# A change to a kernel

A Trainium2 kernel in raw Bass for eight cores. Each change is traced through the code before it is run; then its result is given, and at the end why.

## The inputs

The reference program's inputs, by name, type and shape, before any split over the cores:

~~~text
L0_attn_hidden_states: float32 [2, 1024, 256]
L0_attn_Wq: float32 [256, 256]
L0_attn_Wk: float32 [256, 64]
L0_attn_Wv: float32 [256, 64]
L0_attn_Wo: float32 [256, 256]
L0_ffn_w1: float32 [704, 256]
L0_ffn_w2: float32 [704, 256]
L0_ffn_w3: float32 [256, 704]
L1_attn_wq: float32 [2048, 256]
L1_attn_wk: float32 [512, 256]
L1_attn_wv: float32 [512, 256]
L1_attn_wo: float32 [256, 2048]
L1_ffn_w1: float32 [1024, 256]
L1_ffn_b1: float32 [1024]
L1_ffn_w2: float32 [256, 1024]
L1_ffn_b2: float32 [256]
~~~

## The kernel

This version passes the check below. Parts that the changes do not touch are left out, as marked.

~~~python
from contextlib import ExitStack
import numpy as np
import concourse.bass as bass
from concourse import mybir
F32 = mybir.dt.float32
F16 = mybir.dt.float16
U32 = mybir.dt.uint32
ALU = mybir.AluOpType
ACT = mybir.ActivationFunctionType
AX = mybir.AxisListType
CORES = 8
P = 128
B, S, DM = 2, 1024, 256
CPR = CORES // B
OWN = S // CPR
WIN = 32
SO = WIN + OWN
ROWS = (P, P, WIN)
COL0 = (WIN, WIN + P, 0)
NT = len(ROWS)
ORDER = (0, 2, 1)
NOWN = OWN // P
GROUPS = ((0, WIN + P), (WIN + P, SO))
GTILES = ((0, 2), (1,))
NG = len(GROUPS)
GN = GROUPS[0][1]
NK = S // P
KC = DM // P
EPS = 1e-5
BANK = 512
H0, KV0, D0 = 16, 4, 16
G0 = H0 // KV0
HD0 = H0 + KV0
QKV0 = (H0 + 2 * KV0) * D0
QD = 32
GQC = [G0 * (b - a) for a, b in GROUPS]
KV_ORDER = (0, 2, 1, 3)
PAIRS = H0 // 2
MT = [(g, j, i) for g in range(NG) for j in KV_ORDER for i in range(GQC[g] // P)]
NH = GQC[0] // P
GJ = [(g, j) for g in range(NG) for j in KV_ORDER]
NST = len(GJ) * NK
QTILES = -(-SO // P)
TW = 4 * D0
TMAX = 2 * D0
F0 = 704
FC0 = [P] * (F0 // P) + [F0 % P]
NF0 = len(FC0)
H1, KV1, D1 = 32, 8, 64
G1 = H1 // KV1
QB = 32
NQB = P // QB
LQ = NQB * G1 * QB
NM = NQB * G1
GP1 = KV1 // 2
NU = NOWN * GP1
NR = KV1 * D1
F1 = 1024
NF1 = F1 // P
U_PIECES = 8
MASKED = -60000.0
PROJ = [(0, None), (2, None)] + [(0, u) for u in range(GP1)] + [(1, None)] + [(1, GP1 + u) for u in range(GP1)]
NPJ = len(PROJ)
def build(nc, x_in, cos0, sin0, cos1, sin1, ident, pick, mask, wqkv0, wo0, w1, w2, w3,
          wq1, wk1, wv1, wo1, f1w1, f1b1, f1w2, f1b2, out):
    ctx = ExitStack()
    with ctx:
        def sb(name, shape, dt=F32):
            return ctx.enter_context(nc.sbuf_tensor(name, shape, dt))
        def sem(name):
            return ctx.enter_context(nc.semaphore(name))
        psum = ctx.enter_context(nc.psum_tensor("psum", [P, 8, BANK], F32))
        def bank(i):
            return psum[:, i, :]
        def bank16(i):
            return psum[:, i, :].bitcast(F16)
        def shared(name, words):
            area = sb(name, [P, words])
            def part():
                at = [0]
                def cut(cols, dt=F32):
                    n = cols if dt == F32 else cols // 2
                    a = area[:, at[0]:at[0] + n]
                    at[0] += n
                    assert at[0] <= words, (name, at[0], words)
                    return a if dt == F32 else a.bitcast(dt)
                return cut
            return part
        id32 = sb("id32", [P, P])
        id16 = sb("id16", [P, P], F16)
        pick_s = sb("pick_s", [P, P])
        mask16 = sb("mask16", [P, 2, LQ], F16)
        c0 = sb("c0", [P, NK, 8])
        s0 = sb("s0", [P, NK, 8])
        c1 = sb("c1", [P, NT, 32])
        s1 = sb("s1", [P, NT, 2, 32])
        wqkv0_s = sb("wqkv0_s", [P, KC, QKV0])
# ... lines 98 to 113 left out
        NLN = NK + 2 * NT + NOWN
# ... lines 115 to 125 left out
        KT1 = sb("KT1", [P, GP1, SO])
        area0 = shared("area0", 3 * NK * DM)
        cut = area0()
        xk = cut(NK * DM).rearrange("p (t d) -> p t d", t=NK)
        xkn = cut(NK * DM).rearrange("p (t d) -> p t d", t=NK)
        xkT = cut(KC * S).rearrange("p (k s) -> p k s", k=KC)
        cut = area0()
        Vb = cut(NOWN * NQB * GP1 * P).rearrange("p (b g d) -> p b g d", b=NOWN * NQB, g=GP1)
        NFR = 4
        gate = cut(NFR * GN).rearrange("p (r n) -> p r n", r=NFR)
        hhi = cut(8 * SO, F16).rearrange("p (f n) -> p f n", f=8)
        area1 = shared("area1", 7936)
        cut = area1()
        QTf = cut(PAIRS * SO, F16)
        QT = [QTf[:, PAIRS * a:PAIRS * b].rearrange("p (i s) -> p i s", i=PAIRS) for a, b in GROUPS]
        KT = cut(KV0 // 2 * S, F16).rearrange("p (i s) -> p i s", i=KV0 // 2)
        V0 = cut(NK * KV0 * QD).rearrange("p (t g d) -> p t g d", t=NK, g=KV0)
        PR = 4
        prob0 = cut(PR * G0 * GN).rearrange("p (r n) -> p r n", r=PR)
        cut = area1()
        sT = cut(2 * LQ).rearrange("p (r n) -> p r n", r=2)
        sE = cut(2 * LQ).rearrange("p (r n) -> p r n", r=2)
        PT = cut(2 * LQ).rearrange("p (r n) -> p r n", r=2)
# ... lines 149 to 152 left out
        sboth = cut(2 * NM).rearrange("p (r n) -> p r n", r=2)
        osum = sb("osum", [P, GN])
        area3 = shared("area3", 3200)
        cut = area3()
        QR = 3
        qk32 = cut(QR * HD0 * D0).rearrange("p (r h d) -> p r h d", r=QR, h=HD0)
        ropeA = cut(HD0 * 8).rearrange("p (h d) -> p h d", h=HD0)
        ropeB = cut(HD0 * 8).rearrange("p (h d) -> p h d", h=HD0)
        T16 = cut(QR * HD0 * TW, F16).rearrange("p (r h d) -> p r h d", r=QR, h=HD0)
        cut = area3()
        hid = cut(NFR * GN).rearrange("p (r n) -> p r n", r=NFR)
        hlo = cut(8 * SO, F16).rearrange("p (f n) -> p f n", f=8)
        on = sb("on", [P, KV0, SO])
        mneg = sb("mneg", [P, len(MT) + 2 * NH], F16)
        warm = sb("warm", [P, BANK], F16)
        vals = sb("vals", [P, NT, NR])
        less16 = sb("less16", [P, 2 * KC * F1 // U_PIECES], F16)
        area2 = shared("area2", 2 * KC * F0 + NF0 * DM + 2 * KC * F1)
        cut = area2()
        raw1 = cut(KC * F0)
        raw2 = cut(KC * F0)
        raw3 = cut(NF0 * DM)
        raw4 = cut(KC * F1)
        raw5 = cut(NF1 * DM)
        cut = area2()
        rA = cut(2 * NR).rearrange("p (r n) -> p r n", r=2)
        rB = cut(2 * NR).rearrange("p (r n) -> p r n", r=2)
        rot = cut(2 * NR).rearrange("p (r n) -> p r n", r=2)
        QT1 = cut(2 * G1 * P).rearrange("p (r c s) -> p r c s", r=2, c=G1)
        xk_loaded = [sem(f"xk_loaded{i}") for i in range(4)]
        ident_loaded = sem("ident_loaded")
        loaded = sem("loaded")
        rawt_loaded = sem("rawt_loaded")
        rawu_loaded = sem("rawu_loaded")
        x_loaded = sem("x_loaded")
        wo0_zeroed = sem("wo0_zeroed")
        wo0_loaded = sem("wo0_loaded")
        l1_loaded = sem("l1_loaded")
        wo1_loaded = sem("wo1_loaded")
        x_stored = sem("x_stored")
        id16_done = sem("id16_done")
        wzero = sem("wzero")
        absdone = sem("absdone")
        ones_done = sem("ones_done")
        sum_ready = sem("sum_ready")
        thr_done = sem("thr_done")
        qstep = sem("qstep")
        less_done = sem("less_done")
        u_done = sem("u_done")
        warm_zeroed = sem("warm_zeroed")
        pad_filled = sem("pad_filled")
        prep = sem("prep")
        vb_zeroed = sem("vb_zeroed")
        stat_done = sem("stat_done")
        var_ready = sem("var_ready")
        eps_added = sem("eps_added")
        rstd_ready = sem("rstd_ready")
        xn_ready = sem("xn_ready")
        xn_moved = sem("xn_moved")
        xT_ready = sem("xT_ready")
        qkv_ready = sem("qkv_ready")
        v0_out = sem("v0_out")
        rope_mul = sem("rope_mul")
        rope_done = sem("rope_done")
        hi_done = sem("hi_done")
        lo_done = sem("lo_done")
        qa_ready = sem("qa_ready")
        qb_ready = sem("qb_ready")
        kT_ready = sem("kT_ready")
        qa_moved = sem("qa_moved")
        qb_moved = sem("qb_moved")
        kT_moved = sem("kT_moved")
        half_ready = sem("half_ready")
        half_done = sem("half_done")
        comb_done = sem("comb_done")
        max_ready = sem("max_ready")
        max_done = sem("max_done")
        mrow_ready = sem("mrow_ready")
        mrow_moved = sem("mrow_moved")
        st_ready = sem("st_ready")
        exp_done = sem("exp_done")
        pv_done = sem("pv_done")
        osum_done = sem("osum_done")
        den_ready = sem("den_ready")
        orec_done = sem("orec_done")
        o_done = sem("o_done")
        wo_ready = sem("wo_ready")
        xa_res = sem("xa_res")
        hi2_done = sem("hi2_done")
        lo2_done = sem("lo2_done")
        up_ready = sem("up_ready")
        gate_done = sem("gate_done")
        hid_done = sem("hid_done")
        hhi_done = sem("hhi_done")
        hlo_done = sem("hlo_done")
        down_ready = sem("down_ready")
        xb_res = sem("xb_res")
        b2_done = sem("b2_done")
        xd_res = sem("xd_res")
        wh_done = sem("wh_done")
        wl_done = sem("wl_done")
        xh_done = sem("xh_done")
        xo_moved = sem("xo_moved")
        pj_ready = sem("pj_ready")
        pj_read = sem("pj_read")
        pj_rot = sem("pj_rot")
        tr_ready = sem("tr_ready")
        tr_moved = sem("tr_moved")
        vp_ready = sem("vp_ready")
        vp_moved = sem("vp_moved")
        vb_placed = [sem(f"vb_placed{i}") for i in range(NT)]
        sc_ready = sem("sc_ready")
        sT_done = sem("sT_done")
        mx_done = sem("mx_done")
        mb_done = sem("mb_done")
        sub_done = sem("sub_done")
        ex_done = sem("ex_done")
        sm_done = sem("sm_done")
        sb_done = sem("sb_done")
        rc_done = sem("rc_done")
        nrm_done = sem("nrm_done")
        pT_done = sem("pT_done")
        pv1_ready = sem("pv1_ready")
        pv1_moved = sem("pv1_moved")
        op_done = sem("op_done")
        xc_res = sem("xc_res")
        block = ctx.enter_context(nc.Block())
        dve, act, pe, pool = nc.vector, nc.scalar, nc.tensor, nc.gpsimd
        MM = pe.matmul
        LN_ORDER = [(0, t) for t in range(NK)] + [(1, 0), (1, 2), (2, 0), (2, 2), (1, 1), (2, 1), (3, 0), (3, 1)]
        def ln_index(use, t):
            return LN_ORDER.index((use, t))
        def ln_stats(e, use, t):
            i = ln_index(use, t)
            rows = P if use == 0 else ROWS[t]
            src = xk[:, t, :] if use == 0 else x[0:rows, t, :]
            dve.bn_stats(stats[0:rows, i, :], src).then_inc(stat_done, 1)
            e.wait_ge(stat_done, i + 1)
            dve.bn_aggr(mv[0:rows, i, :], stats[0:rows, i, :]).then_inc(var_ready, 1)
        def ln_pow(e, use, t, n=1):
            i = ln_index(use, t)
            rows = P if use == 0 else ROWS[t]
            r = rstd[0:rows, i:i + n]
            e.wait_ge(var_ready, i + n)
            pool.tensor_scalar(r, mv[0:rows, i:i + n, 1], EPS, None, ALU.add).then_inc(eps_added, n)
            e.wait_ge(eps_added, i + n)
            pool.tensor_tensor(r, r, mhalf[0:rows, 0:n], ALU.pow).then_inc(rstd_ready, n)
        def ln_norm(e, use, t):
            i = ln_index(use, t)
            rows = P if use == 0 else ROWS[t]
            e.wait_ge(rstd_ready, i + 1)
            if use >= 2:
                e.wait_ge(xn_moved, ln_index(use - 1, t) + 1)
            src, dst = (xk[:, t, :], xkn[:, t, :]) if use == 0 else (x[0:rows, t, :], xn[0:rows, t, :])
            dve.tensor_scalar(dst, src, mv[0:rows, i, 0:1], rstd[0:rows, i:i + 1], ALU.subtract, ALU.mult).then_inc(xn_ready, 1)
        def ln_turn(e, use, t, dst):
            rows = P if use == 0 else ROWS[t]
            src = xkn[:, t, :] if use == 0 else xn[0:rows, t, :]
            e.wait_ge(xn_ready, ln_index(use, t) + 1)
            for k in range(KC):
                last = pe.transpose(dst[:, k, :], src[:, k * P:(k + 1) * P], id32[0:rows, 0:rows])
            last.then_inc(xn_moved, 1)
        SUM_BANK = 7
        THR_OPS = 4
        SB = KV0 * NK
        EARLY_SLOTS = (
            "half half half half half max max row max max max max row max max max out max max row max max max out "
            "max max row max max max max out row max max max ").split()
        LATE_SLOTS = (
            "row out max max max out max row max max max out max row out out ").split()
        SINGLE = {("row", 0): 6, ("row", 5): 4, ("out", 3): 0, ("out", 4): 4, ("row", 6): 3, ("out", 5): 3, ("row", 7): 0,
                  ("out", 6): 1, ("out", 7): 6}
        slots = []
        pair = 0
        counts = {"half": 0, "max": NH, "row": 0, "out": 0}
        for kind in EARLY_SLOTS + LATE_SLOTS:
            late = len(slots) >= len(EARLY_SLOTS)
            if (kind, counts[kind]) in SINGLE:
                b = SINGLE[kind, counts[kind]]
            else:
                b = 0 if late else pair
                pair = 2 - pair
            slots.append((kind, counts[kind], b))
            counts[kind] += 1
        def max_tiles(r):
            return [m for m in range(len(MT)) if MT[m][0:2] == GJ[r]]
        nth = [[s[0] for s in slots[:n + 1]].count(kind) for n, (kind, _, _) in enumerate(slots)]
        def emptied(n):
            kind = slots[n][0]
            signal = {"half": half_done, "max": max_done, "row": mrow_moved, "out": o_done}[kind]
            return signal, nth[n] + (NH if kind == "half" else 0)
        def last_use(b, before):
            return max(n for n in range(before) if slots[n][2] == b)
        def half_bank(i):
            return 7 if i % 2 else 5
        def query_pieces(u):
            for g, (a, b) in enumerate(GROUPS):
                lo, hi = max(a, u * P), min(b, (u + 1) * P)
                if lo < hi:
                    yield g, lo - a, hi - a, lo - u * P
        def exp_count(step, part=0):
            return 2 * step + part if step < SB else 2 * SB + step - SB
        def half_rows(j):
            return slice(TW * (j // 2), TW * (j // 2) + TW)
        def max_row(j):
            return slice(TW * (j // 2) + TMAX, TW * (j // 2) + TMAX + 1)
        def head_pairs(j, first=0, n=G0):
            return slice(G0 * (j % 2) + first, G0 * (j % 2) + first + n)
        def paired(area, u, h0, h1):
            return area[:, u % QR, h0:h1, :].rearrange("p (i e) (r d) -> p e i r d", e=2, r=4)
        def by_half(area, u, h0, h1):
            return area[:, u % QR, h0:h1, :].rearrange("p (e i) d -> p e i d", e=2)
        def score_bank(step, part=0):
            return 4 + (2 * step + part) % 3 if step < SB else 5 + (step - SB) % 2
        def group_size(step):
            a, b = GROUPS[GJ[step // NK][0]]
            return b - a
        WO_BANK = {0: 2, 2: 3, 1: 4}
        TURN_BANK = (3, 5)
        UP_BANKS = ((4, 2), (6, 7))
        DOWN_BANK = {0: 3, 2: 4, 1: 7}
        def up_index(layer, g, f):
            return NF0 * g + f if layer == 0 else 2 * NF0 + NF1 * g + f
        def columns(layer, g):
            return GROUPS[g] if layer == 0 else (COL0[g], COL0[g] + P)
        def split_high(e, layer, g):
            a, b = columns(layer, g)
            src = bank(TURN_BANK[g] if layer == 0 else 2)[:, 0:KC * (b - a)].rearrange("p (k s) -> p k s", k=KC)
            e.wait_ge(xn_moved, ln_index(1, GTILES[g][-1]) + 1 if layer == 0 else ln_index(3, g) + 1)
            act.copy(xhi[:, :, a:b], src).then_inc(hi2_done, 1)
        def split_low(e, layer, g):
            a, b = columns(layer, g)
            src = bank(TURN_BANK[g] if layer == 0 else 2)[:, 0:KC * (b - a)].rearrange("p (k s) -> p k s", k=KC)
            e.wait_ge(hi2_done, 2 * layer + g + 1)
            dve.tensor_tensor(xlo[:, :, a:b], src, xhi[:, :, a:b], ALU.subtract).then_inc(lo2_done, 1)
# ... lines 388 to 401 left out
        def up1_bank(g, f):
            return UP1_BANKS[(NF1 * g + f) % len(UP1_BANKS)]
        def minus_max(e, engine, u):
            e.wait_ge(mb_done, u + 1)
            if u >= 2:
                e.wait_ge(pT_done, u - 1)
            engine.tensor_tensor(sE[:, u % 2, :].rearrange("p (m c) -> p m c", c=QB),
                                 sT[:, u % 2, :].rearrange("p (m c) -> p m c", c=QB),
                                 mboth[:, u % 2, :].unsqueeze(2).to_broadcast([P, NM, QB]), ALU.subtract).then_inc(sub_done, 1)
        def normalise(e, engine, u):
            e.wait_ge(rc_done, u + 1)
            v = sE[:, u % 2, :].rearrange("p (m c) -> p m c", c=QB)
            engine.tensor_tensor(v, v, sboth[:, u % 2, :].unsqueeze(2).to_broadcast([P, NM, QB]), ALU.mult).then_inc(nrm_done, 1)
        V_ORDER = (0, 2, 1)
        VP = tuple((q, part, ev) for q in range(NQB) for part in range(2) for ev in range(2))
        def value_moves(i):
            t = V_ORDER[i]
            first = NQB * t if t < NOWN else -1
            return [(q, part, ev, first + q + part) for q, part, ev in VP
                    if q < ROWS[t] // QB and 0 <= first + q + part < NOWN * NQB]
        V_MOVES = [16 * len(value_moves(i)) for i in range(NT)]
        RAW_W = [wk1_s[:]] + [wq1_s[:, :, g * NR:(g + 1) * NR] for g in range(GP1)]
        RAW_W.insert(2, wv1_s[:])
        V_PIECE = 2
        def weight_piece(u):
            g = None if u is None else u % GP1
            return 0 if g is None else (1 if g == 0 else g + 2)
        def weight_halves(n):
            if n == 0:
                return halves0[:, :, 0, :], halves0[:, :, 1, :]
            both = RAW_W[n - 1].bitcast(F16)
            return both[:, :, 0:NR], both[:, :, NR:2 * NR]
        def weight_high(e, n):
            if n == 0:
                e.wait_ge(l1_loaded, 16 * 6)
            else:
                e.wait_ge(wl_done, n)
            act.copy(weight_halves(n)[0], RAW_W[n]).then_inc(wh_done, 1)
        def weight_low(e, n):
            e.wait_ge(wh_done, n + 1)
            high, low = weight_halves(n)
            pool.tensor_tensor(low, RAW_W[n], high, ALU.subtract).then_inc(wl_done, 1)
        @block.sync
        def _(e):
            def loads(signal, *pairs):
                for dst, src in pairs:
                    e.dma_start(dst, src).then_inc(signal, 16)
            for i in range(4):
                loads(xk_loaded[i], (xk[:, 2 * i:2 * i + 2, :],
                                     x_in[2 * i * P:2 * (i + 1) * P, :].rearrange("(t p) d -> p t d", p=P)))
            for i in range(4):
                e.wait_ge(xk_loaded[i], 16)
            e.wait_ge(loaded, 16 * 3)
            loads(rawt_loaded,
                  (raw1.rearrange("p (k f) -> p k f", k=KC), w1.rearrange("(k p) f -> p k f", p=P)),
                  (raw2.rearrange("p (k f) -> p k f", k=KC), w2.rearrange("(k p) f -> p k f", p=P)),
                  (raw3.rearrange("p (k f) -> p k f", f=DM)[:, 0:5, :], w3[0:640, :].rearrange("(k p) f -> p k f", p=P)),
                  (raw3[0:64, 5 * DM:], w3[640:704, :]))
            loads(rawu_loaded,
                  (raw4.rearrange("p (k f) -> p k f", k=KC), f1w1.rearrange("(k p) f -> p k f", p=P)),
                  (raw5.rearrange("p (k f) -> p k f", f=DM), f1w2.rearrange("(k p) f -> p k f", p=P)))
            loads(x_loaded, (pick_s[:], pick), (x[:, 0:NOWN, :], x_in[WIN:SO, :].rearrange("(t p) d -> p t d", p=P)),
                  (x[0:WIN, NOWN, :], x_in[0:WIN, :]))
            e.wait_ge(wo0_zeroed, 1)
            for h in range(G0):
                loads(wo0_loaded, (wo0_s[QD * h:QD * h + D0, :, :],
                                   wo0.rearrange("(j h d) f -> h d j f", h=G0, d=D0)[h]))
            loads(l1_loaded,
                  (mask16[:].rearrange("p a n -> p (a n)"), mask),
                  (c1[:].rearrange("p t c -> p (t c)"), cos1),
                  (s1[:].rearrange("p t a c -> p (t a c)"), sin1),
                  (wk1_s[:], wk1.rearrange("(k p) f -> p k f", p=P)),
                  (wq1_s[:], wq1.rearrange("(k p) f -> p k f", p=P)),
                  (wv1_s[:], wv1.rearrange("(k p) f -> p k f", p=P)))
            loads(wo1_loaded,
                  (wo1_s[:], wo1.rearrange("(k p) f -> p k f", p=P)),
                  (b1c[:], f1b1),
                  (b2r[:], f1b2.rearrange("(a n) -> a n", a=1).to_broadcast([P, DM])))
            for i in range(NT):
                e.wait_ge(vp_moved, i + 1)
                if i == 0:
                    e.wait_ge(vb_zeroed, 1)
                for q, part, ev, b in value_moves(i):
                    quad = QB * (2 * part + ev)
                    loads(vb_placed[i], (Vb[quad:quad + QB, b, :, ev * D1:(ev + 1) * D1],
                                         vals[QB * q:QB * q + QB, i, :].rearrange("p (g e d) -> p g e d", e=2, d=D1)[:, :, ev, :]))
            for t in range(NOWN):
                e.wait_ge(xd_res, t + 1)
                e.dma_start(out[t * P:(t + 1) * P, :], x[:, t, :]).then_inc(x_stored, 16)
            e.wait_ge(x_stored, 16 * NOWN)
        @block.tensor
        def _(e):
            def queries(m):
                g, j, i = MT[m]
                return QT[g][half_rows(j), head_pairs(j), :].rearrange("p h s -> p (h s)")[:, i * P:(i + 1) * P]
            def keys(j, first, n):
                return KT[half_rows(j), j % 2, first:first + n]
            def half(m, second, b):
                j = MT[m][1]
                MM(bank(b), queries(m), keys(j, second * BANK, BANK), start=True, stop=True, tile_position=(TW * (j // 2), 0)
                   ).then_inc(half_ready, 1)
            e.wait_ge(warm_zeroed, 1)
            def keep_warm(n, b):
                for _ in range(n):
                    MM(bank(b), warm[:, 0:P], warm[:], start=True, stop=True)
            keep_warm(14, 7)
            e.wait_ge(ident_loaded, 16)
            def turn_keys(t):
                if t >= 2:
                    e.wait_ge(xT_ready, t - 1)
                ln_turn(e, 0, t, bank(t % 2)[:, 0:KC * P].rearrange("p (k s) -> p k s", k=KC))
            def qkv0(u):
                e.wait_ge(xT_ready, u + 1)
                if u >= 2:
                    e.wait_ge(rope_mul, u - 1)
                    e.wait_ge(v0_out, u - 1)
                if u == 0:
                    e.wait_ge(loaded, 16 * 3)
                first = 0 if u < QTILES else H0 * D0
                for k in range(KC):
                    last = MM(bank(2 + u % 2)[:, first:QKV0], xkT[:, k, u * P:(u + 1) * P], wqkv0_s[:, k, first:],
                              start=(k == 0), stop=(k == KC - 1))
                last.then_inc(qkv_ready, 1)
            def turn_qk(u):
                if u == 0:
                    e.wait_ge(id16_done, 1)
                e.wait_ge(lo_done, u + 1)
                groups = ((4, 0, 4, qa_ready, qa_moved), (5, 4, 8, qb_ready, qb_moved), (6, 8, 10, kT_ready, kT_moved))
                for o, i0, i1, ready, moved in groups[0 if u < QTILES else 2:]:
                    rows = min(P, SO - u * P) if o < 6 else P
                    if u >= 1:
                        e.wait_ge(moved, u)
                    for i in range(i0, i1):
                        last = pe.transpose(bank16(o)[:, (i - i0) * P:(i - i0) * P + rows],
                                            T16[0:rows, u % QR, 2 * i:2 * i + 2, :].rearrange("p e c -> p (e c)"), id16[0:rows, 0:rows])
                    last.then_inc(ready, 1)
            def first_half(i):
                if i == 0:
                    e.wait_ge(qa_moved, QTILES)
                    e.wait_ge(qb_moved, QTILES)
                    e.wait_ge(kT_moved, NK // 2)
                if i >= 2:
                    e.wait_ge(half_done, i - 1)
                half(i, 0, half_bank(i))
            def slot_ready(n):
                kind, which, b = slots[n]
                before = [] if kind == "row" and which == 0 else [m for m in range(n) if slots[m][2] == b or (b == 1 and slots[m][0:3:2] == ("max", 0))]
                if before:
                    signal, value = emptied(before[-1])
                    e.wait_ge(signal, value)
                if (kind, which) == ("row", 5):
                    e.wait_ge(exp_done, exp_count(SB))
                if (kind, which) in (("row", 6), ("out", 5)):
                    e.wait_ge(lo2_done, 1)
                if n == 0:
                    e.wait_ge(kT_moved, NK)
                    e.wait_ge(rope_mul, NK)
                    e.wait_ge(v0_out, NK)
            def key_maxima(n, part):
                kind, which, b = slots[n]
                j = MT[which][1]
                return MM(bank(b + part), queries(which), keys(j, part * BANK, BANK), start=True, stop=True, tile_position=(TW * (j // 2), 0))
            def slot(n):
                slot_ready(n)
                kind, which, b = slots[n]
                if kind == "half":
                    half(which, 1, b)
                elif kind == "max":
                    key_maxima(n, 0)
                    key_maxima(n, 1).then_inc(max_ready, 1)
                elif kind == "row":
                    if which == 0:
                        e.wait_ge(comb_done, 1)
                    else:
                        e.wait_ge(max_done, max_tiles(which)[-1] + 1 - NH)
                    at = max_row(GJ[which][1])
                    dst = psum[at, b, :].bitcast(F16)
                    for i, m in enumerate(max_tiles(which)):
                        last = MM(dst[:, i * P:(i + 1) * P], mneg[:, m:m + 1], id16[:],
                                  start=True, stop=True, is_transpose=True, tile_position=(0, at.start))
                    last.then_inc(mrow_ready, 1)
                else:
                    n = group_size(NK * which)
                    if which == 0:
                        e.wait_ge(x_loaded, 16 * 3)
                    e.wait_ge(osum_done, which + 1)
                    MM(bank(b)[:, 0:n], pick_s[:], osum[:, 0:n], start=True, stop=True).then_inc(den_ready, 1)
            def weight_totals():
                e.wait_ge(ones_done, 1)
                e.wait_ge(absdone, 6)
                e.wait_ge(half_done, NH)
                MM(bank(SUM_BANK)[:, 0:6], ones[:], wabs[:, 0:6], start=True, stop=False, skip_group_check=True)
                MM(bank(SUM_BANK)[:, 2:3], ones[:], wabs[:, 3:4], start=False, stop=True, skip_group_check=True).then_inc(sum_ready, 1)
            def scores0(step, part):
                r, kt = divmod(step, NK)
                g, j = GJ[r]
                if kt == 0 and part == 0:
                    e.wait_ge(mrow_moved, r + 1)
                used = [exp_count(n, i) for n in range(max(0, step - 2), step) for i in range(2 if n < SB else 1)
                        if score_bank(n, i) == score_bank(step, part)]
                if used:
                    e.wait_ge(exp_done, used[-1] + 1)
                first, heads = (2 * part, 2) if g == 0 else (0, G0)
                q = QT[g][half_rows(j), head_pairs(j, first, heads), :].rearrange("p h s -> p (h s)")
                MM(bank(score_bank(step, part))[:, 0:heads * group_size(step)], keys(j, kt * P, P), q,
                   start=True, stop=True, tile_position=(TW * (j // 2), 0)).then_inc(st_ready, 1)
            def products(step):
                r, kt = divmod(step, NK)
                n = group_size(step)
                if kt == 0:
                    if r >= 1:
                        e.wait_ge(osum_done, r)
                    else:
                        e.wait_ge(thr_done, THR_OPS)
                e.wait_ge(exp_done, exp_count(step + 1))
                for h in range(G0):
                    last = MM(psum[QD * h:QD * h + QD, 7, 0:n], V0[:, kt, GJ[r][1], :], prob0[:, step % PR, h * n:(h + 1) * n],
                              start=(kt == 0), stop=(kt == NK - 1), tile_position=(0, QD * h))
                last.then_inc(pv_done, 1)
            def out0(t, j):
                last = MM(bank(WO_BANK[t])[0:ROWS[t], 0:DM], on[:, j, COL0[t]:COL0[t] + ROWS[t]], wo0_s[:, j, :],
                          start=(j == 0), stop=(j == KV0 - 1))
                if j == KV0 - 1:
                    last.then_inc(wo_ready, 1)
            def turn0(g):
                a, b = GROUPS[g]
                dst = bank(TURN_BANK[g])[:, 0:KC * (b - a)].rearrange("p (k s) -> p k s", k=KC)
                for t in GTILES[g]:
                    ln_turn(e, 1, t, dst[:, :, COL0[t] - a:COL0[t] - a + ROWS[t]])
            def up0(g, f):
                a, b = GROUPS[g]
                n, size = up_index(0, g, f), FC0[f]
                if f == 0:
                    e.wait_ge(qstep, 3 * 4)
                    e.wait_ge(lo2_done, g + 1)
                    if g == 0:
                        e.wait_ge(o_done, KV0 + 1)
                if f >= 2:
                    e.wait_ge(hid_done, n - 1)
                o = bank(UP_BANKS[g][f % 2])[0:size, 0:2 * GN].rearrange("p (w s) -> p w s", w=2)
                for i, w in enumerate((t1, t2)):
                    for k in range(KC):
                        for part, xs in enumerate((xhi, xlo)):
                            last = MM(o[:, i, 0:b - a], w[:, k, f * P:f * P + size], xs[:, k, a:b],
                                      start=(k == 0 and part == 0), stop=(k == KC - 1 and part == 1))
                last.then_inc(up_ready, 1)
            def down0(t):
                g = 1 if t == 1 else 0
                if t == 0:
                    e.wait_ge(o_done, KV0 + 2)
                else:
                    e.wait_ge(hid_done, NF0 * (g + 1))
                for f, size in enumerate(FC0):
                    e.wait_ge(hlo_done, up_index(0, g, f) + 1)
                    for part, hs in enumerate((hhi, hlo)):
                        last = MM(bank(DOWN_BANK[t])[0:ROWS[t], 0:DM], hs[0:size, f, COL0[t]:COL0[t] + ROWS[t]], t3[0:size, f, :],
                                  start=(f == 0 and part == 0), stop=(f == NF0 - 1 and part == 1))
                last.then_inc(down_ready, 1)
            def turn_x(t):
                if t != ORDER[0]:
                    e.wait_ge(xo_moved, ORDER.index(t))
                if t == 1:
                    e.wait_ge(vp_moved, 2)
                ln_turn(e, 2, t, bank(2)[:, 0:KC * ROWS[t]].rearrange("p (k s) -> p k s", k=KC))
            def halves_product(o, t, piece):
                rows, cols = ROWS[t], slice(COL0[t], COL0[t] + ROWS[t])
                e.wait_ge(wl_done, piece + 1)
                high, low = weight_halves(piece)
                terms = [(xs, k, w) for k in range(KC) for xs, w in ((xqhi, high), (xqhi, low), (xqlo, high))]
                for i, (xs, k, w) in enumerate(terms):
                    last = MM(o[0:rows, :], xs[:, k, cols], w[:, k, :], start=(i == 0), stop=(i == len(terms) - 1))
                return last
            def project(n):
                t, u = PROJ[n]
                e.wait_ge(xo_moved, ORDER.index(t) + 1)
                if n < 2:
                    signal, value = emptied(last_use(n, len(slots)))
                    e.wait_ge(signal, value)
                else:
                    e.wait_ge(pj_read, n - 1)
                halves_product(bank(n % 2), t, weight_piece(u)).then_inc(pj_ready, 1)
            def attend(step, n=None):
                beside = n is not None and slots[n][0] == "max"
                if step < 0:
                    e.wait_ge(prep, 2)
                    scores0(0, 0)
                    scores0(0, 1)
                else:
                    if step + 1 < NST:
                        scores0(step + 1, 0)
                    if beside:
                        slot_ready(n)
                        last = key_maxima(n, 0)
                    if step + 1 < SB:
                        scores0(step + 1, 1)
                    if beside:
                        key_maxima(n, 1).then_inc(max_ready, 1)
                    if step >= 2 and step % 2 == 0:
                        products(step - 2)
                        products(step - 1)
                if n is not None and not (beside and step >= 0):
                    slot(n)
            def out0_early(g):
                if g == 0:
                    e.wait_ge(wo0_loaded, 16 * G0)
                    signal, value = emptied(last_use(2, len(slots)))
                    e.wait_ge(signal, value)
                else:
                    e.wait_ge(xb_res, 2)
                e.wait_ge(o_done, KV0 * (g + 1) - 1)
                for j in range(KV0 - 1):
                    for t in GTILES[g]:
                        out0(t, j)
            def out0_last(g):
                e.wait_ge(o_done, KV0 * (g + 1))
                for t in GTILES[g]:
                    out0(t, KV0 - 1)
            def turn_heads(n):
                rows = ROWS[PROJ[n][0]]
                if n >= 1:
                    e.wait_ge(tr_moved, n)
                e.wait_ge(pj_rot, n + 1)
                for c in range(4):
                    last = pe.transpose(bank(3)[:, c * P:c * P + rows], rot[0:rows, n % 2, c * P:(c + 1) * P], id32[0:rows, 0:rows])
                last.then_inc(tr_ready, 1)
            def values(i):
                t = V_ORDER[i]
                if i >= 1:
                    e.wait_ge(vp_moved, i)
                else:
                    e.wait_ge(xo_moved, 2)
                if t == 1:
                    e.wait_ge(xo_moved, NT)
                halves_product(bank(2), t, V_PIECE).then_inc(vp_ready, 1)
            def scores(u):
                s, gp = u // GP1, u % GP1
                n = [m for m in range(NPJ) if PROJ[m][1] == u][0]
                e.wait_ge(tr_moved, n + 1)
                if u >= 2:
                    e.wait_ge(sT_done, u - 1)
                elif u == 0:
                    e.wait_ge(xa_res, NT)
                else:
                    e.wait_ge(lo2_done, 2)
                o = 4 + u % 2
                MM(bank(o)[:, 0:LQ], id16[:], mask16[:, 1 if s == 0 else 0, :], start=True, stop=False, skip_group_check=True)
                for q in range(NQB):
                    for part in range(2):
                        k0 = (NQB * s + q + 1 - part) * QB
                        for ev in range(2):
                            quad = 32 * (2 * part + ev)
                            rows = slice(ev * D1, (ev + 1) * D1)
                            last = MM(psum[quad:quad + 32, o, q * P:(q + 1) * P], KT1[rows, gp, k0:k0 + QB],
                                      QT1[rows, u % 2, :, q * QB:(q + 1) * QB],
                                      start=False, stop=True, tile_position=(ev * D1, quad), skip_group_check=True)
                last.then_inc(sc_ready, 1)
            def outputs(u):
# ... lines 759 to 768 left out
                for q in range(NQB):
                    o = bank(6).rearrange("p (h s) -> p h s", h=G1)[:, :, q * QB:(q + 1) * QB]
                    last = MM(o, Vb[:, NQB * s + q, gp, :],
                              PT[:, u % 2, q * P:(q + 1) * P].rearrange("p (h s) -> p h s", h=G1), start=True, stop=True)
                last.then_inc(pv1_ready, 1)
            def out1(u):
# ... lines 775 to 781 left out
                for h in range(G1):
                    last = MM(bank(7)[:, s * DM:(s + 1) * DM], OT1[:, u % 2, h, :], wo1_s[:, G1 * gp + h, :],
                              start=(gp == 0 and h == 0), stop=(gp == GP1 - 1 and h == G1 - 1))
                last.then_inc(op_done, 1)
            def turn1(t):
                if t:
                    e.wait_ge(lo2_done, 2 + t)
                ln_turn(e, 3, t, bank(2)[:, 0:KC * P].rearrange("p (k s) -> p k s", k=KC))
            def up1(t, f):
# ... lines 791 to 794 left out
                if n == 0:
                    e.wait_ge(u_done, U_PIECES)
                    e.wait_ge(pj_read, NPJ)
                    e.wait_ge(tr_moved, NPJ)
                if n >= len(UP1_BANKS):
                    e.wait_ge(gate_done, 2 * NF0 + n - len(UP1_BANKS) + 1)
                for k in range(KC):
                    for part, xs in enumerate((xhi, xlo)):
                        last = MM(bank(up1_bank(t, f))[:, 0:P], u1[:, k, f * P:(f + 1) * P], xs[:, k, a:b],
                                  start=(k == 0 and part == 0), stop=(k == KC - 1 and part == 1))
                last.then_inc(up_ready, 1)
            def down1(t):
                a, b = columns(1, t)
                e.wait_ge(sT_done, NU)
                for f in range(NF1):
                    e.wait_ge(hlo_done, up_index(1, t, f) + 1)
                    for part, hs in enumerate((hhi, hlo)):
                        last = MM(bank(4 + t)[:, 0:DM], hs[:, f, a:b], u2[:, f, :],
                                  start=(f == 0 and part == 0), stop=(f == NF1 - 1 and part == 1))
                last.then_inc(down_ready, 1)
            for n in range(3):
# ... lines 816 to 987 left out
        def _(e):
# ... lines 989 to 1002 left out
            def move_keys(t):
                e.wait_ge(xn_moved, t + 1)
                act.copy(xkT[:, :, t * P:(t + 1) * P],
                         bank(t % 2)[:, 0:KC * P].rearrange("p (k s) -> p k s", k=KC)).then_inc(xT_ready, 1)
# ... lines 1007 to 1030 left out
            def move_qb(u):
                e.wait_ge(qb_ready, u + 1)
                for g, a, b, r in query_pieces(u):
                    last = act.copy(QT[g][:, G0:2 * G0, a:b],
                                    bank16(5)[:, 0:G0 * P].rearrange("p (i s) -> p i s", i=G0)[:, :, r:r + b - a])
                last.then_inc(qb_moved, 1)
            def row(r):
                g, j = GJ[r]
                b = [s[2] for s in slots if s[0:2] == ("row", r)][0]
                e.wait_ge(mrow_ready, r + 1)
                src = psum[max_row(j), b, :].bitcast(F16)[:, 0:GQC[g]]
                act.copy(QT[g][max_row(j), head_pairs(j), :], src.rearrange("p (h s) -> p h s", h=G0)).then_inc(mrow_moved, 1)
            def output_sums(r):
                n = group_size(NK * r)
                e.wait_ge(pv_done, (r + 1) * NK)
                if r >= 1:
                    e.wait_ge(o_done, r)
                act.copy(osum[:, 0:n], bank(7)[:, 0:n]).then_inc(osum_done, 1)
            def exps0(step):
                g = GJ[step // NK][0]
                n = (2 if g == 0 else G0) * group_size(step)
                for part in range(2 - g):
# ... lines 1053 to 1057 left out
            def gates(g, f):
                n, size = up_index(0, g, f), FC0[f]
                a, b = GROUPS[g]
                e.wait_ge(up_ready, n + 1)
                if n >= NFR:
                    e.wait_ge(hid_done, n - NFR + 1)
                act.activation(gate[0:size, n % NFR, 0:b - a], bank(UP_BANKS[g][f % 2])[0:size, 0:b - a], ACT.Tanh, scale=0.5
                               ).then_inc(gate_done, 1)
            def move_x(t):
                e.wait_ge(xn_moved, ln_index(2, t) + 1)
                act.copy(xqhi[:, :, COL0[t]:COL0[t] + ROWS[t]],
                         bank(2)[:, 0:KC * ROWS[t]].rearrange("p (k s) -> p k s", k=KC)).then_inc(xh_done, 1)
# ... lines 1070 to 1080 left out
            def move_values(i):
                rows = ROWS[V_ORDER[i]]
                e.wait_ge(vp_ready, i + 1)
                act.copy(vals[0:rows, i, :], bank(2)[0:rows, :]).then_inc(vp_moved, 1)
            def exps(u):
                e.wait_ge(sub_done, u + 1)
                act.activation(sE[:, u % 2, :], sE[:, u % 2, :], ACT.Exp, scale=float(D1) ** -0.5).then_inc(ex_done, 1)
            def move_outputs(u):
                e.wait_ge(pv1_ready, u + 1)
                if u >= 2:
                    e.wait_ge(op_done, u - 1)
                act.copy(OT1[:, u % 2, :, :], bank(6).rearrange("p (h s) -> p h s", h=G1)).then_inc(pv1_moved, 1)
            def gelus(t, f):
                n = up_index(1, t, f)
                e.wait_ge(up_ready, n + 1)
                if n >= NFR:
                    e.wait_ge(hlo_done, n - NFR + 1)
                act.activation(hid[:, n % NFR, 0:P], bank(up1_bank(t, f))[:, 0:P], ACT.Gelu, bias=b1c[:, f:f + 1]).then_inc(gate_done, 1)
# ... lines 1099 to 1237 left out
        def _(e):
            def half_max(i, second, b):
                e.wait_ge(half_ready, NH * second + i + 1)
                with nc.allow_low_precision(reason="a stabiliser: the same rounded value is in numerator and denominator"):
                    at = len(MT) + NH * second + i
                    dve.tensor_reduce(mneg[:, at:at + 1], bank(b), AX.X, ALU.max, negate=True).then_inc(half_done, 1)
            dve.memset(ones[:], 1.0).then_inc(ones_done, 1)
            dve.memset(wo0_s[:], 0.0).then_inc(wo0_zeroed, 1)
            def thresholds():
                e.wait_ge(sum_ready, 1)
                for row, sign in enumerate((1.0, -1.0)):
                    dve.tensor_scalar(thr[:, row, 0:3], bank(SUM_BANK)[:, 0:3], sign * 0.5 / (DM * F0), sign * 0.5e-8, ALU.mult, ALU.add
                                      ).then_inc(thr_done, 1)
                    dve.tensor_scalar(thr[:, row, 3:5], bank(SUM_BANK)[:, 4:6], sign / (DM * F1), 0.7, ALU.mult, ALU.mult
                                      ).then_inc(thr_done, 1)
            def key_stats(t):
                e.wait_ge(xk_loaded[t // 2], 16)
                ln_stats(e, 0, t)
# ... lines 1256 to 1277 left out
            def move_qa(u):
                e.wait_ge(qa_ready, u + 1)
                for g, a, b, r in query_pieces(u):
                    last = dve.tensor_copy(QT[g][:, 0:G0, a:b],
                                           bank16(4)[:, 0:G0 * P].rearrange("p (i s) -> p i s", i=G0)[:, :, r:r + b - a])
                last.then_inc(qa_moved, 1)
            def move_k(u):
                e.wait_ge(kT_ready, u + 1)
                dve.tensor_copy(KT[:, :, u * P:(u + 1) * P],
                                bank16(6)[:, 0:KV0 // 2 * P].rearrange("p (i s) -> p i s", i=KV0 // 2)).then_inc(kT_moved, 1)
            def first_half_max(i):
                half_max(i, 0, half_bank(i))
            def empty(n):
                kind, which, b = slots[n]
                if kind == "half":
                    half_max(which, 1, b)
                    if which == NH - 1:
                        e.wait_ge(half_done, 2 * NH)
                        first = len(MT)
                        dve.tensor_tensor(mneg[:, 0:NH], mneg[:, first:first + NH], mneg[:, first + NH:first + 2 * NH],
                                          ALU.min).then_inc(comb_done, 1)
                elif kind == "max":
                    e.wait_ge(max_ready, nth[n])
                    with nc.allow_low_precision(reason="a stabiliser: the same rounded value is in numerator and denominator"):
                        dve.tensor_reduce(mneg[:, which:which + 1], psum[:, b:b + 2, :], AX.XY, ALU.max,
                                          negate=True).then_inc(max_done, 1)
                elif kind == "out":
                    g, j = GJ[which]
                    first, end = GROUPS[g]
                    e.wait_ge(den_ready, which + 1)
                    if which >= 1:
                        e.wait_ge(o_done, which)
                    inverse = bank(b)[:, 0:end - first]
                    dve.reciprocal(inverse, inverse).then_inc(orec_done, 1)
                    e.wait_ge(orec_done, which + 1)
                    dve.tensor_tensor(on[:, j, first:end], osum[:, 0:end - first], inverse, ALU.mult).then_inc(o_done, 1)
            def residual(use, t, src, done):
                dve.tensor_tensor(x[0:ROWS[t], t, :], src, x[0:ROWS[t], t, :], ALU.add).then_inc(done, 1)
            def hidden(g, f):
                n, size = up_index(0, g, f), FC0[f]
                a, b = GROUPS[g]
                e.wait_ge(gate_done, n + 1)
                if n >= NFR:
                    e.wait_ge(hlo_done, n - NFR + 1)
                dve.scalar_tensor_tensor(hid[0:size, n % NFR, 0:b - a], gate[0:size, n % NFR, 0:b - a], 1.0,
                                         bank(UP_BANKS[g][f % 2])[0:size, GN:GN + b - a], ALU.add, ALU.mult).then_inc(hid_done, 1)
            def after_down0(i):
                t = ORDER[i]
                e.wait_ge(down_ready, i + 1)
                rows = x[0:ROWS[t], t, :]
                dve.scalar_tensor_tensor(rows, bank(DOWN_BANK[t])[0:ROWS[t], 0:DM], 0.5, rows, ALU.mult, ALU.add).then_inc(xb_res, 1)
                e.wait_ge(xb_res, i + 1)
                ln_stats(e, 2, t)
            def after_out0(t):
                e.wait_ge(wo_ready, ORDER.index(t) + 1)
                if t == ORDER[0]:
                    e.wait_ge(x_loaded, 16 * 3)
                residual(1, t, bank(WO_BANK[t])[0:ROWS[t], 0:DM], xa_res)
                e.wait_ge(xa_res, ORDER.index(t) + 1)
                ln_stats(e, 1, t)
# ... lines 1338 to 1354 left out
            def move_low(t):
                e.wait_ge(xh_done, ORDER.index(t) + 1)
                cols = slice(COL0[t], COL0[t] + ROWS[t])
                dve.tensor_tensor(xqlo[:, :, cols], bank(2)[:, 0:KC * ROWS[t]].rearrange("p (k s) -> p k s", k=KC),
                                  xqhi[:, :, cols], ALU.subtract).then_inc(xo_moved, 1)
            def both_parts(dst, src, u, op, done):
                own, before = src[0:64, u % 2, :], src[64:P, u % 2, :]
                dve.tensor_tensor(dst[0:64, u % 2, :], own, before, op)
                dve.tensor_tensor(dst[64:P, u % 2, :], own, before, op).then_inc(done, 1)
            def turn_max(u):
# ... lines 1365 to 1368 left out
                e.wait_ge(sT_done, u + 1)
                dve.tensor_reduce(smax[:, u % 2, :], sT[:, u % 2, :].rearrange("p (m c) -> p m c", c=QB), AX.X, ALU.max
                                  ).then_inc(mx_done, 1)
                e.wait_ge(mx_done, u + 1)
                both_parts(mboth, smax, u, ALU.max, mb_done)
            def denominators(u):
                e.wait_ge(ex_done, u + 1)
# ... lines 1376 to 1383 left out
            def turn_back(u):
                e.wait_ge(nrm_done, u + 1)
                if u >= 2:
                    e.wait_ge(pv1_ready, u - 1)
                dve.transpose(PT[:, u % 2, :], sE[:, u % 2, :]).then_inc(pT_done, 1)
            def after_out1(t):
                e.wait_ge(op_done, GP1 * (t + 1))
                residual(3, t, bank(7)[:, t * DM:(t + 1) * DM], xc_res)
                e.wait_ge(xc_res, t + 1)
                ln_stats(e, 3, t)
# ... lines 1394 to 1405 left out
            def after_down1(t):
                e.wait_ge(down_ready, NT + t + 1)
                e.wait_ge(b2_done, t + 1)
                residual(4, t, bank(4 + t)[:, 0:DM], xd_res)
# ... lines 1410 to 1558 left out
        def _(e):
            pool.memset(mhalf[:], -0.5)
            pool.memset(warm[:].bitcast(U32), 0).then_inc(warm_zeroed, 1)
            pool.memset(wabs[:], 0.0).then_inc(wzero, 1)
            pool.memset(V0[:, :, :, D0 + 1:QD], 0.0).then_inc(prep, 1)
# ... lines 1564 to 1575 left out
            def qk_low(u):
                e.wait_ge(hi_done, u + 1)
                if u < QTILES:
                    q16 = paired(T16, u, 0, H0)
                    pool.tensor_tensor(q16[:, :, :, 3, :], by_half(qk32, u, 0, H0), q16[:, :, :, 0, :], ALU.subtract)
                k16 = paired(T16, u, H0, HD0)
                pool.tensor_tensor(k16[:, :, :, 1, :], by_half(qk32, u, H0, HD0), k16[:, :, :, 0, :], ALU.subtract).then_inc(lo_done, 1)
# ... lines 1583 to 1597 left out
            def zero_values():
                e.wait_ge(qkv_ready, NK)
                pool.memset(Vb, 0.0).then_inc(vb_zeroed, 1)
            def rotate(n):
                rows = ROWS[PROJ[n][0]]
                e.wait_ge(pj_read, n + 1)
                if n >= 2:
                    e.wait_ge(tr_ready, n - 1)
                pool.tensor_tensor(rot[0:rows, n % 2, :], rA[0:rows, n % 2, :], rB[0:rows, n % 2, :], ALU.add).then_inc(pj_rot, 1)
            def add_bias(t):
                e.wait_ge(wo1_loaded, 16 * 3)
                e.wait_ge(xn_ready, ln_index(3, t) + 1)
                pool.tensor_tensor(x[:, t, :], x[:, t, :], b2r[:], ALU.add).then_inc(b2_done, 1)
# ... lines 1611 to 1660 left out
def tables(chunk):
# ... lines 1662 to 1670 left out
    def tiles(table):
        t = np.zeros((P, NT, table.shape[1]), np.float32)
        for i in range(NT):
            t[0:ROWS[i], i] = table[COL0[i]:COL0[i] + ROWS[i]]
        return t.reshape(P, -1)
    def packed(table):
        return np.ascontiguousarray(table.reshape(NK, P, -1).transpose(1, 0, 2).reshape(P, -1))
    key, query = np.arange(QB)[:, None], np.arange(QB)[None, :]
    own = np.where(key <= query, 0.0, MASKED)
    before = np.where(key >= query, 0.0, MASKED)
# ... lines 1681 to 1690 left out
def kernel(**inputs):
# ... lines 1692 to 1705 left out
    for c in range(CORES):
        row, chunk = divmod(c, CPR)
        x_in = np.roll(a["L0_attn_hidden_states"][row], WIN - OWN * chunk, axis=0)
        cores.append({"x_in": np.ascontiguousarray(x_in), **tables(chunk), **weights})
    nc = bacc.Bacc("TRN2", target_bir_lowering=False, num_devices=CORES)
    args = [nc.dram_tensor(k, v.shape, mybir.dt.from_np(v.dtype), kind="ExternalInput").ap() for k, v in cores[0].items()]
    out = nc.dram_tensor("out_0", (OWN, DM), F32, kind="ExternalOutput").ap()
# ... lines 1713 to 1716 left out
~~~

## The check

Each version is built for the chip and then run in the instruction-level simulator with its race detector on. The run must end, and the outputs must be finite and agree with the reference within bounds. A version can fail by a data race, a semaphore race, a deadlock, NaN or inf, wrong values, a read of memory that it has not written, or a refusal by the build. The simulator fills memory that was never written with NaN and refuses most reads of bytes that still belong to an earlier tile.

## Change 1, to the kernel above

~~~diff
--- before.py
+++ after.py
@@ -34,7 +34,7 @@
 QKV0 = (H0 + 2 * KV0) * D0
 QD = 32
 GQC = [G0 * (b - a) for a, b in GROUPS]
-KV_ORDER = (0, 2, 1, 3)
+KV_ORDER = (0, 1, 2, 3)
 PAIRS = H0 // 2
 MT = [(g, j, i) for g in range(NG) for j in KV_ORDER for i in range(GQC[g] // P)]
 NH = GQC[0] // P
@@ -223,6 +223,7 @@
         qb_moved = sem("qb_moved")
         kT_moved = sem("kT_moved")
         half_ready = sem("half_ready")
+        fill_done = sem("fill_done")
         half_done = sem("half_done")
         comb_done = sem("comb_done")
         max_ready = sem("max_ready")
@@ -504,6 +505,10 @@
             def keep_warm(n, b):
                 for _ in range(n):
                     MM(bank(b), warm[:, 0:P], warm[:], start=True, stop=True)
+            def fill_other_half(j, n, b, first=0):
+                at = TW * (1 - j // 2)
+                MM(psum[:, b, first:first + n], warm[at:at + TW, 0:P], warm[at:at + TW, 0:n], start=True, stop=True,
+                   tile_position=(at, 0), skip_group_check=True).then_inc(fill_done, 1)
             keep_warm(14, 7)
             e.wait_ge(ident_loaded, 16)
             def turn_keys(t):
@@ -543,6 +548,7 @@
                 if i >= 2:
                     e.wait_ge(half_done, i - 1)
                 half(i, 0, half_bank(i))
+                fill_other_half(MT[i][1], BANK, 1)
             def slot_ready(n):
                 kind, which, b = slots[n]
                 before = [] if kind == "row" and which == 0 else [m for m in range(n) if slots[m][2] == b or (b == 1 and slots[m][0:3:2] == ("max", 0))]
@@ -557,6 +563,8 @@
                     e.wait_ge(kT_moved, NK)
                     e.wait_ge(rope_mul, NK)
                     e.wait_ge(v0_out, NK)
+                if kind == "max" and which == NH:
+                    e.wait_ge(fill_done, 2 * NH)
             def key_maxima(n, part):
                 kind, which, b = slots[n]
                 j = MT[which][1]
@@ -566,6 +574,7 @@
                 kind, which, b = slots[n]
                 if kind == "half":
                     half(which, 1, b)
+                    fill_other_half(MT[which][1], BANK, b + 1)
                 elif kind == "max":
                     key_maxima(n, 0)
                     key_maxima(n, 1).then_inc(max_ready, 1)
@@ -687,13 +696,20 @@
                     scores0(0, 0)
                     scores0(0, 1)
                 else:
+                    alone = not beside and step + 1 < NST and (step < NK or step % NK not in (1, 2))
+                    j = GJ[min(step + 1, NST - 1) // NK][1]
+                    spare = (GN, 2 * GN) if step + 1 < SB else (GN, BANK - GN)
                     if step + 1 < NST:
                         scores0(step + 1, 0)
+                    if alone:
+                        fill_other_half(j, spare[1], 7, spare[0])
                     if beside:
                         slot_ready(n)
                         last = key_maxima(n, 0)
                     if step + 1 < SB:
                         scores0(step + 1, 1)
+                        if alone:
+                            fill_other_half(j, spare[1], 7, spare[0])
                     if beside:
                         key_maxima(n, 1).then_inc(max_ready, 1)
                     if step >= 2 and step % 2 == 0:
~~~

### Trace

1. The diff, hunk by hunk.
- `KV_ORDER` goes from (0, 2, 1, 3) to (0, 1, 2, 3), which reorders `MT` and `GJ`.
- A new semaphore `fill_done` is made.
- `fill_other_half(j, n, b, first)` multiplies zeroed `warm` rows of the half that `j` does not use into `psum[:, b, first:first + n]`, with `start=True`, `skip_group_check=True`, and increments `fill_done`.
- `first_half` adds a fill of bank 1, 512 columns.
- `slot_ready` adds a wait on `fill_done` of 2 * NH before the first max slot.
- A "half" slot adds a fill of bank b + 1.
- `attend` adds fills of bank 7 from column GN, once or twice a step, when `alone`.

2. Constants. `GROUPS` is (0, 160), (160, 288), so GN = 160. GQC is 4 * 160 = 640 and 4 * 128 = 512. NH = 5, NK = 8, SB = 4 * 8 = 32, NST = 64. `MT` holds 20 + 16 = 36 entries, of which 31 are max slots.

3. Does the new order break a user of j? The first five `MT` entries stay (0, 0, i). `out0_early` waits for `KV0 * (g + 1) - 1` outputs, then uses j = 0, 1, 2. The first three in the old order were 0, 2, 1 and now are 0, 1, 2: the same set, with 3 last in both. `max_tiles` and `half_rows` are derived from `GJ` and `MT`, so they follow. `max_row(j)` is row 32 or 96, both legal column tiles for the transposes. The printed users of j close by those derivations.

4. Is the fill a legal operand with written data? `warm` is [128, 512] F16, zeroed by `pool.memset(warm[:].bitcast(U32), 0).then_inc(warm_zeroed, 1)`, and PE has `e.wait_ge(warm_zeroed, 1)` at its head. Rows `at:at+64` with `at` 0 or 64 match `tile_position=(at, 0)`. The stationary operand has 128 columns, so the output spans all 128 partitions, hence all four quadrants. At n = 512 the output is exactly one bank. The product is finite zeros.

5. Does the early fill of bank 1 meet another user? `turn_keys` puts odd t in bank 1 and ScalarE's `move_keys` reads it, giving `xT_ready`. `first_half(0)` waits `qa_moved` and `qb_moved` of 3 and `kT_moved` of 4; the last by itself does not prove key tiles 5 and 7 have left bank 1. Whether `qkv0(7)`, which waits `xT_ready` of 8, is issued earlier on PE lies in the omitted schedule. This stays open as a possible race.

6. Slot fills. Pair alternates 0, 2, 0, 2, 0 for the five half slots, so fills go to banks 1, 3, 1, 3, 1. Slot 0 waits `kT_moved`, `rope_mul` and `v0_out` of 8, which frees banks 2 and 3 and, through the qkv chain, bank 1. The first max slot (n = 5) takes banks 2 and 3, whose earlier PE writes came from a different row tile when the tiles differ. Fill count by then is 5 + 5 = 10 = 2 * NH, and the wait asks for 10. The printed `attend` fills need row 0 moved, and row 0 is slot 7, behind this wait. All increments come from PE in order. The wait can be met.

7. Bank 7 during attention: what else lives there? `products(step)` writes `psum[QD * h:QD * h + QD, 7, 0:n]` with `start=(kt == 0)`, and accumulates over kt = 0..7. Four heads cover all four quadrants. The fill takes columns 160:480 for step + 1 < 32, and 160:512 after, so its bytes do not overlap columns 0:n. The data are disjoint; the question is the written bits.

8. What does `start=True` do to those bits? The Trainium skill's PSUM page states that a `first_mm` matmul clears the bits over the entire 2 KiB bank, on each 32-partition quadrant it writes, whichever columns it names, and that a later matmul without the flag overwrites where the bit is clear. The fill writes all quadrants of bank 7. So every fill clears the bits of columns 0:n for all four heads. `skip_group_check=True` removes only the group check.

9. Do fills fall inside an open accumulation? Group r has its products issued at even steps: step 8r+2 issues kt 0, 1; 8r+4 issues 2, 3; 8r+6 issues 4, 5; 8r+8 issues 6, 7. A harmless fill would sit after 8r+8's products and before 8r+10's, that is at step residues 1 or 2 (the residue-2 fill precedes its step's products). `alone` has `step < NK or step % NK not in (1, 2)`, so from step 8 on it excludes exactly those. Every other fill, at residues 0, 3, 4, 5, 6, 7, lands inside an open group.

10. Middle trip, r = 4 (g = 1), steps 32 to 40, supposing no max slot beside. Step 34: `products(32)` starts, `products(33)` accumulates. Step 35: `scores0(36, 0)`, then a fill of bank 7 with start, bits clear. Step 36: another fill before `products(34)`; that product has start=False, finds clear bits, and overwrites. Key tiles 0 and 1 are lost. Later fills at 37 to 40 lose further tiles, and the last at step 40 precedes `products(38)`, so only kt 6, 7 survive.

11. Could every such step be `beside`, leaving no fill? `beside` needs a max slot at that step. Steps 0..62 outside the residue exclusion number 63 - 14 = 49. There are 31 max slots and one is taken per step, so at least 18 eligible steps have a fill. Harmless ones are only those before `products(0)`: steps 0, 1, 2. At least 15 fills are inside groups, provided the omitted schedule calls `attend` once for each step, as `NST` and the product pairs require. Closed against the change.

12. Does the lost data show? `V0` keeps D0 = 16 value columns and the `pick_s` product over `osum` supplies the denominators, so numerator and denominator lose the same tiles. The quotient is finite, a softmax over a subset of keys. It feeds `on`, `out0` and the residual, so the output deviates without NaN.

13. Races in bank 7. ScalarE's `act.copy(osum[:, 0:n], bank(7)[:, 0:n])` follows `pv_done` of group r, met at step 8r+8; residues 1 and 2 carry no fill, and `products` at 8r+10 waits `osum_done`. Fills from 8r+11 follow it, so that pair is ordered. For steps 0 to 2, VectorE's `thresholds` reads bank 7, and on PE `thr_done` is waited only in `products(0)`. If step 0, 1 or 2 is alone, the order rests on the omitted placement of `weight_totals` and `thresholds`. Possible, not shown.

14. Weighing. The loss of partial sums in bank 7 follows from printed lines on every schedule; the bank 1 and threshold races hang on omitted order. No wait becomes unsatisfiable in the printed lines. The forecast is finite values that differ from the reference: the padding matmul's `start=True` wipes the accumulation bits of the attention outputs that share its bank.

Verdict before the run: it gives wrong values (chance of passing: 9 in 100).

### Result

The version failed with a data race.

~~~text
PsumBankConflict: PSUM bank conflict (core 0): PE WRITE(psum) and the earlier DVE READ(psum) both use PSUM bank 7, partitions 0-31, and nothing orders them: the earlier instruction is DVE instruction #88 and engine PE is only synchronized with DVE instructions through #83.
Prior Instruction I-2617 : DVE TensorScalarPtr out=[dt.float32@thr_set+8:[[10, 128], [1, 2]]] in=[dt.float32@psum_set+3588:[[4096, 128], [1, 2]], -0.000003814697265625, 0.7] op0=AluOpType.mult reverse0=False op1=AluOpType.mult reverse1=False apply_transpose=False is_tensor_scalar_addr=False is_scalar_tensor_tensor=False is_tensor_tensor_scan=False negate_second_output=False  update:S[thr_done]++1
Current Instruction I-341 :  PE Matmult out=[dt.float32@psum_set+3744:[[4096, 128], [1, 320]]] in=[dt.float16@warm_set+32768:[[512, 64], [1, 320]], dt.float16@warm_set+32768:[[512, 64], [1, 128]]] start_tensor_calc=True stop_tensor_calc=True tile_size=(64, 128) tile_position=(64, 0)  update:S[fill_done]++1
~~~

## Trying a fix

Step 13 names this race: `I-341` is a 320-column `fill_other_half` into bank 7, `I-2617` (DVE #88) a `thresholds` read; PE knows DVE through #83. Fills must follow `products(0)`, keep the bits of steps 8 to 10, and order a row-tile switch.

~~~diff
--- before.py
+++ after.py
@@ -506,7 +506,11 @@
                 for _ in range(n):
                     MM(bank(b), warm[:, 0:P], warm[:], start=True, stop=True)
+            fills = []
             def fill_other_half(j, n, b, first=0):
                 at = TW * (1 - j // 2)
-                MM(psum[:, b, first:first + n], warm[at:at + TW, 0:P], warm[at:at + TW, 0:n], start=True, stop=True,
+                if fills and fills[-1] != at:
+                    e.wait_ge(fill_done, len(fills))
+                fills.append(at)
+                MM(psum[:, b, first:first + n], warm[at:at + TW, 0:P], warm[at:at + TW, 0:n], start=(first == 0), stop=True,
                    tile_position=(at, 0), skip_group_check=True).then_inc(fill_done, 1)
             keep_warm(14, 7)
@@ -697,5 +701,5 @@
                     scores0(0, 1)
                 else:
-                    alone = not beside and step + 1 < NST and (step < NK or step % NK not in (1, 2))
+                    alone = not beside and step + 1 < NST and step > 2 and step % NK not in (1, 2)
                     j = GJ[min(step + 1, NST - 1) // NK][1]
                     spare = (GN, 2 * GN) if step + 1 < SB else (GN, BANK - GN)
~~~

From step 3 every fill follows the `thr_done` wait of `products(0)`, so the threshold reads are over. Without the start flag, fills from column 160 leave the bits of columns 0:n alone; full-bank fills keep it. The new wait counts only PE fills already issued, so it can be met. The remaining risks are the group check on mixed matmuls in bank 7 and a race in an omitted order; both look smaller than the faults closed. Chance of passing: 77 in 100.

The patched version passed the check.

The run confirms the patched version in the simulator; it was not run on a chip. It cures the fault and keeps `KV_ORDER` and the other fills, giving up those of steps 0, 1 and 2. No run tested the hunks singly: that `start=(first == 0)` saves the sums rests on the PSUM page, and whether the `fill_done` wait at a row-tile switch is needed was not shown.

## Why change 1 failed

PE's only printed wait for `thr_done` is inside `products`, at `kt == 0`, r = 0. `attend` calls `products(0)` at step 2, after that step's fills, while `step < NK or ...` admits steps 0, 1 and 2. The calls of `attend` are in left-out lines; the message, in which PE knows DVE only through #83, shows that a fill did run before that wait. The Trainium skill's PSUM page keys collisions by bank and quadrant, so disjoint columns give no order. In the unchanged kernel nothing but `products` wrote bank 7 in `attend`, behind that wait.

The chip is exposed too: that page says an overlapping PE write and VectorE read raise `PSUM_COLLISION` and give wrong data. Whether they overlap depends on timing; not run.

The trace in hindsight. Step 13 held the real pair, "`thr_done` is waited only in `products(0)`", but left it as possible, and step 14 ranked it below wrong values. Step 11 had called steps 0, 1, 2 "harmless"; that holds only for accumulation. The printed `step < NK` lets fills in there, and a race found at an early fill stops the run before outputs are compared. That should have put the data race first. Step 7 had already narrowed the view: it took disjoint columns to leave only the written bits in question, although `thresholds` still reads that bank.

The lost accumulation of steps 8 to 12 rests on the PSUM page, and its counts recount correctly (49 eligible steps, 31 max slots, 18 left, 15 beyond the first three); no run shows it. The patched version drops it with `start=(first == 0)`, since the fills of bank 7 begin at column 160.

A further place went unvisited. With the new order `at` changes from 64 to 0 when j goes from 1 to 2, and back when it goes from 3 to 0, so fills write bank 7 from different row tiles, at the second group's change from 1 to 2 with no wait for the earlier fill. The PSUM page says different row tiles may not access one bank at the same time. Full-row `products` are issued between them, and no run shows whether queue order suffices; the patched version waits on `fill_done` at each change. Step 6 noticed differing row tiles only for banks 2 and 3.

To carry over. When a filler matmul is added to a PSUM bank, find what orders it against every access by another engine, earlier or later, to that bank in the quadrants that it writes, and check this for every trip of the fill, the first ones above all; free columns in the bank give no protection.
